# A change to a kernel

A Trainium2 kernel in raw Bass. Each change is traced through the code before it is run; then its result is given, and at the end why.

## The inputs

From the reference program:

~~~python
kernel_name = 'mk_xattn_ffn_d1_seqx_r8_0c4b07'
~~~

The reference program's inputs, by name, type and shape:

~~~text
x: float32 [4, 256, 256]
ctx_2048: float32 [4, 512, 256]
mask_BxS2_bk0: bool [4, 512]
L0_ffn_w1: float32 [1024, 256]
L0_ffn_w2: float32 [256, 1024]
~~~

## The kernel

This version passes the check below. Parts that the changes do not touch are left out, as marked.

~~~python
from contextlib import ExitStack
import concourse.bass as bass
from concourse import mybir
P = 128
WARM = 7
LN_EPS = 1e-5
Q_EPS = 1e-5
Q_MAX = 127.0
DEV_EPS = Q_EPS * LN_EPS ** 0.5
MASKED = 1e30
ROUND = 12582912.0
BF16_ROUND = 128.0
def attention_and_ffn(nc: bass.Bass, x: bass.AP, ctx: bass.AP, mask: bass.AP, w1: bass.AP,
                      w2: bass.AP, out: bass.AP):
    f32r = mybir.dt.float32r
    f32, bf16, u8 = mybir.dt.float32, mybir.dt.bfloat16, mybir.dt.uint8
    ALU, ACT, AX = mybir.AluOpType, mybir.ActivationFunctionType, mybir.AxisListType
    B, S, D = x.shape
    M = ctx.shape[1]
    F = w1.shape[0]
    TB = S // P
    T = B * TB
    DC = D // P
    MC = M // P
    FC = F // P
    FH = F // 2
    SCALE = 1.0 / float(D) ** 0.5
# ... lines 28 to 33 left out
    with stack:
        def sbuf(name, shape, dtype):
            return stack.enter_context(nc.sbuf_tensor(name, shape, dtype))
        def psum(name, shape, dtype):
            return stack.enter_context(nc.psum_tensor(name, shape, dtype))
        def sem(name):
            return stack.enter_context(nc.semaphore(name))
# ... lines 41 to 55 left out
        gamma = sbuf("gamma", [P, 2], f32)
# ... lines 57 to 93 left out
        hidden = sbuf("hidden", [P, 2, F], f32)
        hidden_max = sbuf("hidden_max", [P, T + 1], f32)
        hscale_root = sbuf("hscale_root", [P, 1], f32)
        hscale = sbuf("hscale", [P, T], f32)
        hmax = sbuf("hmax", [P, T], f32)
        h2_unit = sbuf("h2_unit", [P, T], f32)
        qscale2 = sbuf("qscale2", [P, T], f32)
        oscale = sbuf("oscale", [P, T], f32)
        h2 = sbuf("h2", [P, 2, F], f32)
        q2 = sbuf("q2", [P, 2, F], bf16)
        q2_T = sbuf("q2_T", [P, 2, FC, P], bf16)
        ps_sv = psum("ps_sv", [P, F], f32)
        ps_s, ps_v = ps_sv[:, 0:M], ps_sv[:, FH:F]
        ps_o = psum("ps_o", [P, 512], f32)
        ps_pq = psum("ps_pq", [P, 512], f32)
        ps_in = psum("ps_in", [P, 512], f32)
        ps_h = psum("ps_h", [P, F], f32)
        ps_r = psum("ps_r", [P, 1024], bf16)
        ps_ob = ps_o[:, :].bitcast(bf16)
        ps_in_b = ps_in[:, :].bitcast(bf16)
# ... lines 114 to 120 left out
        exponents = sem("exponents")
        mask_rows_in, validrows_done, validsum_done = sem("mask_rows_in"), sem("validrows_done"), sem("validsum_done")
        identb_done, bias_done, valid_done = sem("identb_done"), sem("bias_done"), sem("valid_done")
        absum_done, wsum_done, gamma_done = sem("absum_done"), sem("wsum_done"), sem("gamma_done")
        invg_done, wround_done = sem("invg_done"), sem("wround_done")
        wint_done, wt_done, wt_copied = sem("wint_done"), sem("wt_done"), sem("wt_copied")
# ... lines 127 to 140 left out
        hscale_done, hidden_done, hmax_done = sem("hscale_done"), sem("hidden_done"), sem("hmax_done")
        h2unit_done, qscale2_done = sem("h2unit_done"), sem("qscale2_done")
        oscale_done, h2_done, q2_done = sem("oscale_done"), sem("h2_done"), sem("q2_done")
        half_h2, half_q2, half_r = sem("half_h2"), sem("half_q2"), sem("half_r")
        half_copied = [sem("half_copied0"), sem("half_copied1")]
        r_done, r_copied, o_done = sem("r_done"), sem("r_copied"), sem("o_done")
        out_ready, stored = sem("out_ready"), sem("stored")
        def h_bank(t):
            if t < T - 3:
                return ps_h, t
            return (ps_sv, t - 1 if t > T - 3 else 0) if (T - 1 - t) % 2 == 0 else (ps_h, t - 1)
        def r_bank(t):
            if t < T - 3:
                return ps_r, t
            return (ps_in_b, t - 1 if t > T - 3 else 0) if (T - 1 - t) % 2 == 0 else (ps_r, t - 1)
        def o_bank(t):
            if t < T - 4:
                return ps_o, t
            return (ps_pq, t - 1 if t > T - 4 else 0) if (T - 1 - t) % 2 == 1 else (ps_o, t - 1)
        def weight_half(w, half):
            flat = (w1_sb, w2_sb)[w][:, :, :].rearrange("p a b -> p (a b)")
            return flat[:, half * (FC * D // 2):(half + 1) * (FC * D // 2)]
        def weight_T_half(w, half):
            if w == 0:
                return w1_T[:, half, :]
            return w2_T[:, half * (FC // 2):(half + 1) * (FC // 2), :].rearrange("p a b -> p (a b)")
        block = stack.enter_context(nc.Block())
        @block.sync
        def _(sp):
            def load_x(b):
                sp.dma_start(x_sb[:, b * TB:(b + 1) * TB, :], x_d[b]).then_inc(x_in[b], 16)
            def load_ctx(b):
                sp.dma_start(ctx_sb[:, b], ctx_d[b]).then_inc(ctx_in[b], 16)
            sp.dma_start(x_sb[:, 0], x_d[0, :, 0]).then_inc(x_tile_in, 16)
            sp.dma_start(x_sb[:, 1:TB], x_d[0, :, 1:TB]).then_inc(x_in[0], 16)
            sp.dma_start(ctx_sb[:, 0, 0:MC // 2], ctx_d[0, :, 0:MC // 2]).then_inc(ctx_half_in, 16)
            sp.dma_start(ctx_sb[:, 0, MC // 2:MC], ctx_d[0, :, MC // 2:MC]).then_inc(ctx_in[0], 16)
            sp.dma_start(mask_sb[:], mask.partition_broadcast(P)).then_inc(mask_in, 16)
            sp.dma_start(mask_rows[:], mask.rearrange("b (p c) -> p b c", c=MC)).then_inc(mask_rows_in, 16)
            load_x(1)
            sp.dma_start(w1_sb[:, 0:FC // 2], w1_d[:, 0:FC // 2]).then_inc(w1_half_in, 16)
            load_ctx(1)
            sp.dma_start(w1_sb[:, FC // 2:FC], w1_d[:, FC // 2:FC]).then_inc(w1_in, 16)
            load_x(2)
            sp.dma_start(w2_sb[:], w2_d).then_inc(w2_in, 16)
            load_ctx(2)
            for b in range(3, B):
                load_x(b)
                load_ctx(b)
            for t in range(T):
                b, i = divmod(t, TB)
                sp.wait_ge(out_ready, t + 1)
                sp.dma_start(out_d[b, :, i, :], x_sb[:, t, :]).then_inc(stored, 16)
            sp.wait_ge(stored, 16 * T)
        @block.tensor
        def _(pe):
            def x_transposes(b):
                pe.wait_ge(xn_done, TB * (b + 1))
                if b == 1:
                    pe.wait_ge(xt_copied, TB)
                else:
                    pe.wait_ge(ctlo_done, DC * b)
                for dc in range(DC):
                    for i in range(TB):
                        at = (dc * TB + i) * P
                        last = nc.tensor.transpose(ps_in[:, at:at + P],
                                                   xn[:, b * TB + i, dc * P:(dc + 1) * P], ident[:])
                last.then_inc(xt_done, TB)
            def x_tile_transposes(i):
                pe.wait_ge(xn_done, i + 1)
                for dc in range(DC):
                    last = nc.tensor.transpose((ps_in, ps_pq)[i][:, dc * P:(dc + 1) * P], xn[:, i, dc * P:(dc + 1) * P], ident[:])
                last.then_inc(xt_done, 1)
            def warm_up(n):
                pe.wait_ge(ones_done, 1)
                for _ in range(n):
                    nc.tensor.matmul(ps_pq[:, 0:P], ones[:], ones[:], start=True, stop=True)
            def ctx_transposes(b, dc, bank):
                pe.wait_ge(ctx_in[b], 16)
                if b == 1:
                    pe.wait_ge(ct_copied, DC)
                for c in range(MC):
                    last = nc.tensor.transpose(bank[:, c * P:(c + 1) * P],
                                               ctx_sb[:, b, c, dc * P:(dc + 1) * P], ident[:])
                last.then_inc(ct_done, 1)
# ... lines 226 to 253 left out
            def readout(t):
                b = t // TB
                pe.wait_ge(p_copied, t + 1)
                if t >= 1:
                    pe.wait_ge(x1_done, t)
                for c in range(MC):
                    last = nc.tensor.matmul(ps_v[:, 0:D], probs_T[:, t % 2, c * P:(c + 1) * P],
                                            ctx_sb[:, b, c, :], start=(c == 0), stop=(c == MC - 1))
                last.then_inc(v_done, 1)
            def q1_transposes(t):
                pe.wait_ge(q1_done, t + 1)
                pe.wait_ge(p_copied, min(t + 3, T))
                if t == T - 1:
                    pe.wait_ge(q_copied, T - 1)
                for dc in range(DC):
                    last = nc.tensor.transpose(ps_pq[:, dc * P:(dc + 1) * P],
                                               q1[:, t % 2, dc * P:(dc + 1) * P], ident[:])
                last.then_inc(q_done, 1)
            def first_product(t):
                pe.wait_ge(q_copied, t + 1)
                bank, before = h_bank(t)
                if t == 0:
                    pe.wait_ge(wt_copied, 2)
                    pe.wait_ge(gamma_done, 2)
                elif before:
                    pe.wait_ge(hidden_done, before)
                else:
                    pe.wait_ge(x1_done, T)
                for n in range(2):
                    for dc in range(DC):
                        last = nc.tensor.matmul(bank[:, n * FH:(n + 1) * FH], q1_T[:, t, dc, :],
                                                w1_T[:, dc, n * FH:(n + 1) * FH],
                                                start=(dc == 0), stop=(dc == DC - 1))
                    if n == 1 or t == T - 1:
                        last.then_inc(h_done, 1)
            def q2_transposes(t):
                pe.wait_ge(q2_done, t + 1)
                bank, before = r_bank(t)
                if t == 0:
                    pe.wait_ge(wt_copied, 4)
                elif before:
                    pe.wait_ge(r_copied, before)
                else:
                    pe.wait_ge(xt_copied, B)
                for j in range(FC):
                    last = nc.tensor.transpose(bank[:, j * P:(j + 1) * P],
                                               q2[:, t % 2, j * P:(j + 1) * P], ident_b[:])
                last.then_inc(r_done, 1)
            def second_product(t):
                pe.wait_ge(r_copied, t + 1)
                bank, before = o_bank(t)
                if before:
                    pe.wait_ge(out_ready, before)
                elif t > 0:
                    pe.wait_ge(q_copied, T)
                for j in range(FC):
                    last = nc.tensor.matmul(bank[:, 0:D], q2_T[:, t % 2, j, :], w2_T[:, j, :],
                                            start=(j == 0), stop=(j == FC - 1))
                last.then_inc(o_done, 1)
            def q2_transposes_half(n):
                t = T - 1
                pe.wait_ge(half_q2, n + 1)
                pe.wait_ge(r_copied, t - 1 + n)
                for jj in range(FC // 2):
                    j = n * (FC // 2) + jj
                    last = nc.tensor.transpose((ps_in_b, ps_r)[n][:, jj * P:(jj + 1) * P],
                                               q2[:, t % 2, j * P:(j + 1) * P], ident_b[:])
                last.then_inc(half_r, 1)
            def second_product_half(n):
# ... lines 323 to 330 left out
                if n == 1:
                    last.then_inc(o_done, 1)
            def weight_sum(w):
                pe.wait_ge(absum_done, 2 * w + 2)
                if w == 0:
                    pe.wait_ge(ones_done, 1)
                    pe.wait_ge(ctlo_done, DC)
                for half in range(2):
                    last = nc.tensor.matmul(ps_h[:, w * FH:w * FH + 1], ones[:], w_abs_sum[:, 2 * w + half:2 * w + half + 1],
                                            start=(half == 0), stop=(half == 1))
                last.then_inc(wsum_done, 1)
# ... lines 342 to 380 left out
            for t in range(T - 1):
# ... lines 382 to 397 left out
                if t >= 2:
                    q1_transposes(t - 2)
                if nxt:
                    pe.wait_ge(ctlo_done, DC * (nxt - 1) + 1)
                    ctx_transposes(nxt, 1, ps_in)
                readout(t)
                if t >= 4:
                    q2_transposes(t - 4)
                if nxt:
                    x_transposes(nxt)
                if t >= 3:
                    first_product(t - 3)
            prob_transposes(T - 1)
            second_product(T - 6)
            first_product(T - 4)
            readout(T - 1)
            q1_transposes(T - 3)
            first_product(T - 3)
            q1_transposes(T - 2)
            q2_transposes(T - 5)
            q1_transposes(T - 1)
            first_product(T - 2)
            first_product(T - 1)
            q2_transposes(T - 4)
            second_product(T - 5)
            q2_transposes(T - 3)
            second_product(T - 4)
            q2_transposes(T - 2)
            second_product(T - 3)
            q2_transposes_half(0)
# ... lines 428 to 432 left out
        def _(act):
            def ctx_copy(b, dc, bank):
                act.wait_ge(ct_done, DC * b + dc + 1)
                if b >= 3:
                    act.wait_ge(s_done, TB * (b - 1))
                dst = ctx_T_hi[:, b % 2, dc, :] if b else ctx_T0[:, dc, :]
                nc.scalar.activation(dst, bank, ACT.Copy).then_inc(ct_copied, 1)
            def x_copy(b):
                act.wait_ge(xt_done, TB * (b + 1))
                if b >= 3:
                    act.wait_ge(s_done, TB * (b - 1))
                nc.scalar.activation(xn_T_hi[:, b % 2].rearrange("p a b c -> p (a b c)"), ps_in[:],
                                     ACT.Copy).then_inc(xt_copied, TB)
            def softmax_exp(t):
                act.wait_ge(negs_done, t + 1)
                if t >= 2:
                    act.wait_ge(p_done, t - 1)
                nc.scalar.activation(probs[:, t % 2], neg_s[:, t % 2], ACT.Exp, bias=neg_max[:, t:t + 1],
                                     scale=-1.0, accum_out=prob_sum[:, t:t + 1]).then_inc(probs_done, 1)
            def probs_copy(t):
                act.wait_ge(p_done, t + 1)
                if t >= 2:
                    act.wait_ge(v_done, t - 1)
                nc.scalar.activation(probs_T[:, t % 2], ps_pq[:], ACT.Copy).then_inc(p_copied, 1)
            def square(t):
                act.wait_ge(hidden_done, t + 1)
                act.wait_ge(hscale_done, t + 1)
                if t >= 2:
                    act.wait_ge(q2_done, t - 1)
                nc.scalar.activation(h2[:, t % 2], hidden[:, t % 2], ACT.Square,
                                     scale=hscale[:, t:t + 1]).then_inc(h2_done, 1)
            def deviation(t):
                act.wait_ge(negmean_done, t + 1)
                if t >= 2:
                    act.wait_ge(q1_done, t - 1)
                nc.scalar.activation(dev[:, t % 2], x1[:, t], ACT.Identity,
                                     bias=neg_mean[:, t:t + 1]).then_inc(dev_done, 1)
            def deviation_squares(t):
                act.wait_ge(negmean_done, t + 1)
                if t >= 1:
                    act.wait_ge(sqsum_done, t)
                nc.scalar.activation(dev_sq[:], x1[:, t], ACT.Square, bias=neg_mean[:, t:t + 1],
                                     accum_out=dev_sqsum[:, t:t + 1]).then_inc(sqsum_done, 1)
            def q1_copy(t):
                act.wait_ge(q_done, t + 1)
                nc.scalar.activation(q1_T[:, t].rearrange("p a b -> p (a b)"), ps_pq[:, 0:D], ACT.Copy,
                                     bias=-ROUND).then_inc(q_copied, 1)
            def square_half(n):
                t = T - 1
                act.wait_ge(hidden_done, t + 1 + n)
                act.wait_ge(hscale_done, t + 1)
                act.wait_ge(q2_done, t - 1)
                nc.scalar.activation(h2[:, t % 2, n * FH:(n + 1) * FH], hidden[:, t % 2, n * FH:(n + 1) * FH],
                                     ACT.Square, scale=hscale[:, t:t + 1]).then_inc(half_h2, 1)
            def q2_copy(t):
                act.wait_ge(r_done, t + 1)
                if t >= 2:
                    act.wait_ge(o_done, t - 1)
                nc.scalar.activation(q2_T[:, t % 2].rearrange("p a b -> p (a b)"), r_bank(t)[0][:, :], ACT.Copy,
                                     bias=-BF16_ROUND).then_inc(r_copied, 1)
            def q2_copy_first_half():
                act.wait_ge(half_r, 1)
                act.wait_ge(o_done, T - 2)
                nc.scalar.activation(q2_T[:, (T - 1) % 2, 0:FC // 2].rearrange("p a b -> p (a b)"),
                                     ps_in_b[:, 0:FH], ACT.Copy, bias=-BF16_ROUND).then_inc(half_copied[0], 1)
            def weight_abs_sum(w, half):
                at = 2 * w + half
                act.wait_ge(w2_in if w else w1_in if half else w1_half_in, 16)
                if at:
                    act.wait_ge(absum_done, at)
                nc.scalar.activation(w_abs[:], weight_half(w, half), ACT.Abs,
                                     accum_out=w_abs_sum[:, at:at + 1]).then_inc(absum_done, 1)
            def weight_copy(w):
                act.wait_ge(wt_done, 2 * w + 2)
                nc.scalar.activation(weight_T_half(w, 1), ps_ob, ACT.Sign).then_inc(wt_copied, 1)
            ctx_copy(0, 0, ps_h[:, 0:FH])
            weight_abs_sum(0, 0)
# ... lines 510 to 512 left out
            for t in range(T - 1):
                if t >= 1:
                    deviation(t - 1)
                    deviation_squares(t - 1)
                nxt = t // TB + 1 if t >= TB and t % TB == 0 and t // TB + 1 < B else 0
                if nxt:
                    ctx_copy(nxt, 0, ps_in[:])
                probs_copy(t)
                if t >= 4:
                    square(t - 4)
                if t == 0:
                    x_copy(1)
                if t == 3 or t == 4:
                    weight_copy(t - 3)
                if nxt:
                    ctx_copy(nxt, 1, ps_in[:])
# ... lines 529 to 531 left out
                if t == 0:
                    weight_abs_sum(0, 1)
                if t == 1:
                    weight_abs_sum(1, 1)
                if t >= 2:
                    q1_copy(t - 2)
                if t >= 4:
                    q2_copy(t - 4)
                if nxt:
                    x_copy(nxt)
            deviation(T - 2)
            deviation_squares(T - 2)
            probs_copy(T - 1)
            square(T - 5)
            square(T - 4)
            q1_copy(T - 3)
            deviation(T - 1)
            deviation_squares(T - 1)
            q1_copy(T - 2)
            q1_copy(T - 1)
            q2_copy(T - 5)
            square(T - 3)
            square(T - 2)
            q2_copy(T - 4)
            q2_copy(T - 3)
            square_half(0)
            square_half(1)
            q2_copy_first_half()
        @block.vector
        def _(dve):
            def ln1_statistics(lo, hi):
                dve.wait_ge(x_in[lo // TB] if lo else x_tile_in, 16)
                for t in range(lo, hi):
                    nc.vector.bn_stats(ln1_stats[:, t], x_sb[:, t]).then_inc(ln1_st, 1)
                for t in range(lo, hi):
                    dve.wait_ge(ln1_st, t + 1)
                    nc.vector.bn_aggr(ln1_mv[:, :, t], ln1_stats[:, t]).then_inc(ln1_ag, 1)
            def x_tile_copy(i):
                dve.wait_ge(xt_done, i + 1)
                nc.vector.tensor_copy(xn_T0[:, i].rearrange("p a b -> p (a b)"),
                                      (ps_in, ps_pq)[i][:, 0:D]).then_inc(xt_copied, 1)
# ... lines 573 to 582 left out
            def validity_of_partitions():
                dve.wait_ge(mask_rows_in, 16)
                nc.vector.tensor_reduce(valid_rows[:], mask_rows[:], AX.X, ALU.max).then_inc(validrows_done, 1)
            def validity():
                dve.wait_ge(validsum_done, 1)
                nc.vector.tensor_scalar(any_valid[:], ps_o[:, 0:B], 1.0, None, ALU.min).then_inc(valid_done, 1)
            def ctx_low(b, dc, bank):
                dve.wait_ge(ct_copied, DC * b + dc + 1)
                nc.vector.tensor_tensor(ctx_T_lo[:, b % 2, dc, :], bank, ctx_T_hi[:, b % 2, dc, :],
                                        ALU.subtract).then_inc(ctlo_done, 1)
            def x_low(b):
                dve.wait_ge(xt_copied, TB * (b + 1))
                nc.vector.tensor_tensor(xn_T_lo[:, b % 2].rearrange("p a b c -> p (a b c)"), ps_in[:],
                                        xn_T_hi[:, b % 2].rearrange("p a b c -> p (a b c)"),
                                        ALU.subtract).then_inc(xtlo_done, 1)
            def reciprocal_sum(t):
                dve.wait_ge(probs_done, t + 1)
                nc.vector.reciprocal(recip_sum[:, t:t + 1], prob_sum[:, t:t + 1]).then_inc(recip_done, 1)
            def inverse_sum(t):
                b = t // TB
                dve.wait_ge(recip_done, t + 1)
                if t == 0:
                    dve.wait_ge(valid_done, 1)
                nc.vector.tensor_tensor(inv_sum[:, t:t + 1], recip_sum[:, t:t + 1], any_valid[:, b:b + 1],
                                        ALU.mult).then_inc(invsum_done, 1)
            def residual(t):
                dve.wait_ge(invsum_done, t + 1)
                dve.wait_ge(v_done, t + 1)
                nc.vector.scalar_tensor_tensor(out=x1[:, t], in0=ps_v[:, 0:D], scalar=inv_sum[:, t:t + 1],
                                               in1=x_sb[:, t], op0=ALU.mult, op1=ALU.add,
                                               accum_out=x1_sum[:, t:t + 1]).then_inc(x1_done, 1)
            def negative_mean(t):
                dve.wait_ge(x1_done, t + 1)
                nc.vector.tensor_scalar(neg_mean[:, t:t + 1], x1_sum[:, t:t + 1], -1.0 / D, None,
                                        ALU.mult).then_inc(negmean_done, 1)
            def deviation_max(t):
                dve.wait_ge(dev_done, t + 1)
                nc.vector.tensor_reduce(dev_max[:, t:t + 1], dev[:, t % 2], AX.X, ALU.max,
                                        apply_absolute_value=True).then_inc(devmax_done, 1)
            def first_unit(t):
                dve.wait_ge(devmax_done, t + 1)
                nc.vector.tensor_scalar(dev_unit[:, t:t + 1], dev_max[:, t:t + 1], DEV_EPS, 1.0 / Q_MAX,
                                        ALU.max, ALU.mult).then_inc(devunit_done, 1)
            def first_inverse(t):
                dve.wait_ge(devunit_done, t + 1)
                nc.vector.reciprocal(qscale1[:, t:t + 1], dev_unit[:, t:t + 1]).then_inc(qscale1_done, 1)
            def quantise1(t):
                dve.wait_ge(qscale1_done, t + 1)
                if t >= 2:
                    dve.wait_ge(q_done, t - 1)
                nc.vector.tensor_scalar(q1[:, t % 2], dev[:, t % 2], qscale1[:, t:t + 1], ROUND,
                                        ALU.mult, ALU.add).then_inc(q1_done, 1)
            def second_max(t):
                dve.wait_ge(hidden_done, t + 1)
                dve.wait_ge(hscale_done, t + 1)
                nc.vector.tensor_scalar(hmax[:, t:t + 1], hidden_max[:, t:t + 1], hscale[:, t:t + 1],
                                        Q_MAX ** -0.5, ALU.mult, ALU.mult).then_inc(hmax_done, 1)
            def second_unit(t):
                dve.wait_ge(hmax_done, t + 1)
                nc.vector.tensor_scalar(h2_unit[:, t:t + 1], hmax[:, t:t + 1], hmax[:, t:t + 1], Q_EPS / Q_MAX,
                                        ALU.mult, ALU.max).then_inc(h2unit_done, 1)
            def second_inverse(t):
                dve.wait_ge(h2unit_done, t + 1)
                nc.vector.reciprocal(qscale2[:, t:t + 1], h2_unit[:, t:t + 1]).then_inc(qscale2_done, 1)
            def relu_and_max(t):
                dve.wait_ge(h_done, t + 1)
                if t >= 2:
                    dve.wait_ge(h2_done, t - 1)
                nc.vector.tensor_scalar(hidden[:, t % 2], h_bank(t)[0][:, :], 0.0, 0.0, ALU.max, ALU.max,
                                        accum_out=hidden_max[:, t:t + 1]).then_inc(hidden_done, 1)
            def relu_and_max_half(n):
                t = T - 1
                dve.wait_ge(h_done, t + 1 + n)
                dve.wait_ge(h2_done, t - 1)
                nc.vector.tensor_scalar(hidden[:, t % 2, n * FH:(n + 1) * FH],
                                        h_bank(t)[0][:, n * FH:(n + 1) * FH], 0.0, 0.0, ALU.max, ALU.max,
                                        accum_out=hidden_max[:, t + n:t + n + 1]).then_inc(hidden_done, 1)
            def second_max_of_halves():
                t = T - 1
                dve.wait_ge(hidden_done, t + 2)
                dve.wait_ge(hroot_done, 1)
                nc.vector.tensor_scalar(hmax[:, t:t + 1], hidden_max[:, t:t + 1], hidden_max[:, t + 1:t + 2],
                                        hscale_root[:], ALU.max, ALU.mult).then_inc(hmax_done, 1)
            def output(t):
                dve.wait_ge(o_done, t + 1)
                dve.wait_ge(oscale_done, t + 1)
                nc.vector.scalar_tensor_tensor(out=x_sb[:, t], in0=o_bank(t)[0][:, 0:D], scalar=oscale[:, t:t + 1],
                                               in1=x1[:, t], op0=ALU.mult, op1=ALU.add).then_inc(out_ready, 1)
            def quantise2_half(n):
                t = T - 1
                dve.wait_ge(half_h2, n + 1)
                dve.wait_ge(qscale2_done, t + 1)
                dve.wait_ge(r_done, t - 1)
                nc.vector.tensor_scalar(q2[:, t % 2, n * FH:(n + 1) * FH], h2[:, t % 2, n * FH:(n + 1) * FH],
                                        qscale2[:, t:t + 1], BF16_ROUND, ALU.mult,
                                        ALU.add).then_inc(half_q2, 1)
            def q2_copy(t):
                dve.wait_ge(r_done, t + 1)
                dve.wait_ge(o_done, t - 1)
                nc.vector.tensor_scalar(q2_T[:, t % 2].rearrange("p a b -> p (a b)"), r_bank(t)[0][:, :],
                                        BF16_ROUND, None, ALU.subtract).then_inc(r_copied, 1)
            def q2_copy_second_half():
                t = T - 1
                dve.wait_ge(half_r, 2)
                dve.wait_ge(o_done, t - 1)
                nc.vector.tensor_scalar(q2_T[:, t % 2, FC // 2:FC].rearrange("p a b -> p (a b)"), ps_r[:, 0:FH],
                                        BF16_ROUND, None, ALU.subtract).then_inc(half_copied[1], 1)
            def weight_scale(w):
                count = float(D * F)
                g = gamma[:, w:w + 1]
                dve.wait_ge(wsum_done, w + 1)
                nc.vector.tensor_scalar(g, ps_h[:, w * FH:w * FH + 1], 1.0 / count, Q_EPS, ALU.mult,
                                        ALU.add).then_inc(gamma_done, 1)
                dve.wait_ge(gamma_done, w + 1)
                nc.vector.reciprocal(inv_gamma[:, w:w + 1], g).then_inc(invg_done, 1)
            def weight_integers(w, half):
                flat = (w1_int, w2_int)[w][:, :, :].rearrange("p a b -> p (a b)")
                dve.wait_ge(wround_done, 2 * w + half + 1)
                nc.vector.tensor_scalar(flat[:, half * (FC * D // 2):(half + 1) * (FC * D // 2)],
                                        weight_half(w, half), ROUND, None, ALU.subtract).then_inc(wint_done, 1)
            def weight_copy(w):
                dve.wait_ge(wt_done, 2 * w + 1)
                nc.vector.tensor_scalar(weight_T_half(w, 0), ps_r[:], -1.0, 1.0, ALU.max,
                                        ALU.min).then_inc(wt_copied, 1)
# ... lines 707 to 711 left out
            for t in range(TB):
                dve.wait_ge(ln1_rs, t + 1)
                nc.vector.tensor_scalar(xn[:, t], x_sb[:, t], ln1_mv[:, 0, t:t + 1], ln1_rstd[:, t:t + 1],
                                        ALU.subtract, ALU.mult).then_inc(xn_done, 1)
            validity_of_partitions()
            x_tile_copy(0)
# ... lines 718 to 725 left out
            for t in range(T - 1):
                nxt = t // TB + 1 if t >= TB and t % TB == 0 and t // TB + 1 < B else 0
                reciprocal_sum(t)
                if nxt:
                    ctx_low(nxt, 0, ps_in[:])
                if t >= 4:
                    second_unit(t - 4)
                if t >= 1:
                    first_unit(t - 1)
                inverse_sum(t)
                if t >= 4:
                    second_inverse(t - 4)
                if t >= 1:
                    first_inverse(t - 1)
                    quantise1(t - 1)
                mask_and_max(t + 1)
                if t == 3 or t == 4:
                    weight_copy(t - 3)
# ... lines 744 to 757 left out
                if t >= 5:
                    output(t - 5)
                if t == 0 or t == 2:
                    ln1_statistics((t // 2 + 2) * TB, (t // 2 + 3) * TB)
                if t >= 3:
                    relu_and_max(t - 3)
                    second_max(t - 3)
                deviation_max(t)
            reciprocal_sum(T - 1)
            second_unit(T - 5)
            first_unit(T - 2)
            inverse_sum(T - 1)
            first_inverse(T - 2)
            relu_and_max(T - 4)
            residual(T - 1)
            second_inverse(T - 5)
            negative_mean(T - 1)
            quantise1(T - 2)
            output(T - 6)
            deviation_max(T - 1)
            second_max(T - 4)
            first_unit(T - 1)
            first_inverse(T - 1)
            second_unit(T - 4)
            quantise1(T - 1)
            second_inverse(T - 4)
            relu_and_max(T - 3)
            second_max(T - 3)
            second_unit(T - 3)
            relu_and_max(T - 2)
            second_inverse(T - 3)
            second_max(T - 2)
            second_unit(T - 2)
            second_inverse(T - 2)
            output(T - 5)
# ... lines 793 to 806 left out
        def _(pool):
            def ln1_rstd_of(lo, hi):
                pool.wait_ge(ln1_ag, hi)
                nc.gpsimd.tensor_scalar(ln1_ve[:, lo:hi], ln1_mv[:, 1, lo:hi], 1.0, LN_EPS, ALU.mult,
                                        ALU.add).then_inc(ln1_ep, hi - lo)
                pool.wait_ge(ln1_ep, hi)
                nc.gpsimd.tensor_tensor(ln1_rstd[:, lo:hi], ln1_ve[:, lo:hi], neg_half[:, 0:hi - lo],
                                        ALU.pow).then_inc(ln1_rs, hi - lo)
            def ln1_apply(b):
                pool.wait_ge(ln1_rs, TB * (b + 1))
                for n, t in enumerate(range(b * TB, (b + 1) * TB)):
                    nc.gpsimd.tensor_scalar(ln1_shift[:, t:t + 1], ln1_mv[:, 0, t:t + 1],
                                            ln1_rstd[:, t:t + 1], -1.0, ALU.mult,
                                            ALU.mult).then_inc(ln1_sh, 1)
                for n, t in enumerate(range(b * TB, (b + 1) * TB)):
                    pool.wait_ge(ln1_sh, (b - 1) * TB + n + 1)
                    nc.gpsimd.tensor_scalar(xn[:, t], x_sb[:, t], ln1_rstd[:, t:t + 1],
                                            ln1_shift[:, t:t + 1], ALU.mult, ALU.add).then_inc(xn_done, 1)
            def rstd2(t):
                pool.wait_ge(sqsum_done, t + 1)
                nc.gpsimd.tensor_scalar(ln2_ve[:, t:t + 1], dev_sqsum[:, t:t + 1], 1.0 / D, LN_EPS, ALU.mult,
                                        ALU.add).then_inc(ln2_ep, 1)
                pool.wait_ge(ln2_ep, t + 1)
                nc.gpsimd.tensor_tensor(ln2_rstd[:, t:t + 1], ln2_ve[:, t:t + 1], neg_half[:, 0:1],
                                        ALU.pow).then_inc(ln2_rs, 1)
            def hidden_scale(t):
                pool.wait_ge(devunit_done, t + 1)
                pool.wait_ge(ln2_rs, t + 1)
                pool.wait_ge(gamma_done, 1)
                nc.gpsimd.tensor_scalar(hscale[:, t:t + 1], dev_unit[:, t:t + 1], ln2_rstd[:, t:t + 1],
                                        gamma[:, 0:1], ALU.mult, ALU.mult).then_inc(hscale_done, 1)
            def last_hidden_scale():
                pool.wait_ge(hscale_done, T)
                nc.gpsimd.tensor_scalar(hscale_root[:], hscale[:, T - 1:T], Q_MAX ** -0.5, 1.0,
                                        ALU.mult, ALU.mult).then_inc(hroot_done, 1)
            def output_scale(t):
                pool.wait_ge(h2unit_done, t + 1)
                pool.wait_ge(gamma_done, 2)
                nc.gpsimd.tensor_scalar(oscale[:, t:t + 1], h2_unit[:, t:t + 1], gamma[:, 1:2], 1.0,
                                        ALU.mult, ALU.mult).then_inc(oscale_done, 1)
            def quantise2(t):
                pool.wait_ge(h2_done, t + 1)
                pool.wait_ge(qscale2_done, t + 1)
                if t >= 2:
                    pool.wait_ge(r_done, t - 1)
                nc.gpsimd.tensor_scalar(q2[:, t % 2], h2[:, t % 2], qscale2[:, t:t + 1], BF16_ROUND,
                                        ALU.mult, ALU.add).then_inc(q2_done, 1)
            def weight_round(w, half):
                pool.wait_ge(invg_done, w + 1)
                pool.wait_ge(absum_done, 2 * w + half + 1)
                part = weight_half(w, half)
                nc.gpsimd.tensor_scalar(part, part, inv_gamma[:, w:w + 1], ROUND, ALU.mult,
                                        ALU.add).then_inc(wround_done, 1)
            nc.gpsimd.memset(ident[:], 0.0).then_inc(ident_zero, 1)
            nc.gpsimd.memset(neg_half[:], -0.5).then_inc(exponents, 1)
            pool.wait_ge(exponents, 1)
            pool.wait_ge(ident_zero, 1)
            nc.gpsimd.affine_select(out=ident[:], in_=ident[:], compare_op=ALU.not_equal, fill=1.0, base=0,
                                    pattern=[[-1, P]], channel_multiplier=1).then_inc(ident_done, 1)
            for t in range(TB):
                ln1_rstd_of(t, t + 1)
            pool.wait_ge(mask_in, 16)
            for b in range(B):
                nc.gpsimd.tensor_scalar(mask_bias[:, b].rearrange("q (c p) -> q c p", c=MC),
                                        mask_sb[:, b].rearrange("q (p c) -> q c p", c=MC),
                                        MASKED, -MASKED, ALU.mult, ALU.add).then_inc(bias_done, 1)
                if b == 0:
                    ln1_rstd_of(TB, 2 * TB)
                    ln1_apply(1)
            for t in range(T - 1):
                if t == 0 or t == 3:
                    b = 2 if t == 0 else 3
                    ln1_rstd_of(b * TB, (b + 1) * TB)
                    ln1_apply(b)
                if t >= 4:
                    output_scale(t - 4)
                    quantise2(t - 4)
                if t >= 1:
                    rstd2(t - 1)
                if t >= 1:
                    hidden_scale(t - 1)
                if t == 1 or t == 2:
                    weight_round(t - 1, 0)
                    weight_round(t - 1, 1)
            rstd2(T - 2)
            quantise2(T - 5)
            output_scale(T - 5)
            quantise2(T - 4)
            output_scale(T - 4)
            hidden_scale(T - 2)
            rstd2(T - 1)
            hidden_scale(T - 1)
            quantise2(T - 3)
            output_scale(T - 3)
            last_hidden_scale()
# ... lines 902 to 904 left out
_INS = ["x", "ctx_2048", "mask_BxS2_bk0", "L0_ffn_w1", "L0_ffn_w2"]
_OUTS = [((4, 256, 256), "float32")]
def kernel(**inputs):
# ... lines 908 to 913 left out
    for name in _INS:
        a = _np.ascontiguousarray(inputs[name])
        arrays[f"in_{name}_dram"] = a
        args.append(nc.dram_tensor(f"in_{name}_dram", a.shape, _mybir.dt.from_np(a.dtype), kind="ExternalInput").ap())
    for i, (shape, dtype) in enumerate(_OUTS):
        dt = _mybir.dt.from_np(_np.dtype(dtype))
        args.append(nc.dram_tensor(f"out_{i}_dram", shape, dt, kind="ExternalOutput").ap())
# ... lines 921 to 924 left out
~~~

## The check

Each version is built for the chip and then run in the instruction-level simulator with its race detector on. The run must end, and the outputs must be finite and agree with the reference within bounds. A version can fail by a data race, a semaphore race, a deadlock, NaN or inf, wrong values, a read of memory that it has not written, or a refusal by the build. The simulator fills memory that was never written with NaN and refuses most reads of bytes that still belong to an earlier tile. The race detector takes semaphore waits and drains, with what follows from them, as order. Queue order serves between TensorE's matmuls and transposes, except in the row-tile case below; on another engine it does not order a compute instruction's write after an earlier compute instruction's read, whatever the distance. It also counts as data races, when nothing orders them, two engines on one PSUM bank and 32-partition quadrant, reads included; two matmuls from different row tiles of one tiling mode into one bank and quadrant; and two Pool instructions in which different Q7 cores both read or both write the same 16 partitions, the cores being counted from each operand's start partition. A wait on an engine's compute instruction covers its earlier compute instructions. Most reads of SBUF or PSUM bytes last written under another tensor's name are refused, padding included.

## Change 1, to the kernel above

~~~diff
--- before.py
+++ after.py
@@ -10,9 +10,10 @@
 MASKED = 1e30
 ROUND = 12582912.0
 BF16_ROUND = 128.0
+TURNED = 5
 def attention_and_ffn(nc: bass.Bass, x: bass.AP, ctx: bass.AP, mask: bass.AP, w1: bass.AP,
                       w2: bass.AP, out: bass.AP):
-    f32r = mybir.dt.float32r
+    f32r, i16 = mybir.dt.float32r, mybir.dt.int16
     f32, bf16, u8 = mybir.dt.float32, mybir.dt.bfloat16, mybir.dt.uint8
     ALU, ACT, AX = mybir.AluOpType, mybir.ActivationFunctionType, mybir.AxisListType
     B, S, D = x.shape
@@ -102,6 +103,12 @@
         h2 = sbuf("h2", [P, 2, F], f32)
         q2 = sbuf("q2", [P, 2, F], bf16)
         q2_T = sbuf("q2_T", [P, 2, FC, P], bf16)
+        hscale_inv = sbuf("hscale_inv", [P, TURNED], f32)
+        unit_floor = sbuf("unit_floor", [P, TURNED], f32)
+        unit_scaled = sbuf("unit_scaled", [P, TURNED], f32)
+        neg_one = sbuf("neg_one", [P, 1], f32)
+        q2_i = sbuf("q2_i", [P, 2, F], i16)
+        q2_Ti = sbuf("q2_Ti", [P, 2, FC, P], i16)
         ps_sv = psum("ps_sv", [P, F], f32)
         ps_s, ps_v = ps_sv[:, 0:M], ps_sv[:, FH:F]
         ps_o = psum("ps_o", [P, 512], f32)
@@ -145,14 +152,14 @@
         half_copied = [sem("half_copied0"), sem("half_copied1")]
         r_done, r_copied, o_done = sem("r_done"), sem("r_copied"), sem("o_done")
         out_ready, stored = sem("out_ready"), sem("stored")
+        hinv_done, floor_done, scaled_done = sem("hinv_done"), sem("floor_done"), sem("scaled_done")
+        q2_turned, q2_cast_done = sem("q2_turned"), sem("q2_cast_done")
         def h_bank(t):
             if t < T - 3:
                 return ps_h, t
             return (ps_sv, t - 1 if t > T - 3 else 0) if (T - 1 - t) % 2 == 0 else (ps_h, t - 1)
         def r_bank(t):
-            if t < T - 3:
-                return ps_r, t
-            return (ps_in_b, t - 1 if t > T - 3 else 0) if (T - 1 - t) % 2 == 0 else (ps_r, t - 1)
+            return ps_in_b if t == TURNED else ps_r
         def o_bank(t):
             if t < T - 4:
                 return ps_o, t
@@ -187,10 +194,21 @@
             for b in range(3, B):
                 load_x(b)
                 load_ctx(b)
-            for t in range(T):
+            def turn_q2(t):
+                sp.wait_ge(h2_done, t + 1)
+                if t >= 2:
+                    sp.wait_ge(q2_cast_done, t - 1)
+                sp.dma_start_transpose(q2_Ti[:, t % 2], q2_i[:, t % 2]).then_inc(q2_turned, 16)
+            def store(t):
                 b, i = divmod(t, TB)
                 sp.wait_ge(out_ready, t + 1)
                 sp.dma_start(out_d[b, :, i, :], x_sb[:, t, :]).then_inc(stored, 16)
+            turn_q2(0)
+            turn_q2(1)
+            for t in range(T):
+                store(t)
+                if t + 2 < TURNED:
+                    turn_q2(t + 2)
             sp.wait_ge(stored, 16 * T)
         @block.tensor
         def _(pe):
@@ -287,20 +305,21 @@
                     if n == 1 or t == T - 1:
                         last.then_inc(h_done, 1)
             def q2_transposes(t):
-                pe.wait_ge(q2_done, t + 1)
-                bank, before = r_bank(t)
-                if t == 0:
-                    pe.wait_ge(wt_copied, 4)
-                elif before:
-                    pe.wait_ge(r_copied, before)
-                else:
+                pe.wait_ge(q2_done, t + 1 - TURNED)
+                bank = r_bank(t)
+                if bank is ps_in_b:
                     pe.wait_ge(xt_copied, B)
                 for j in range(FC):
                     last = nc.tensor.transpose(bank[:, j * P:(j + 1) * P],
                                                q2[:, t % 2, j * P:(j + 1) * P], ident_b[:])
                 last.then_inc(r_done, 1)
             def second_product(t):
-                pe.wait_ge(r_copied, t + 1)
+                if t < TURNED:
+                    pe.wait_ge(q2_cast_done, t + 1)
+                else:
+                    pe.wait_ge(r_copied, t + 1 - TURNED)
+                if t == 0:
+                    pe.wait_ge(wt_copied, 4)
                 bank, before = o_bank(t)
                 if before:
                     pe.wait_ge(out_ready, before)
@@ -313,7 +332,7 @@
             def q2_transposes_half(n):
                 t = T - 1
                 pe.wait_ge(half_q2, n + 1)
-                pe.wait_ge(r_copied, t - 1 + n)
+                pe.wait_ge(r_copied, t - 1 + n - TURNED)
                 for jj in range(FC // 2):
                     j = n * (FC // 2) + jj
                     last = nc.tensor.transpose((ps_in_b, ps_r)[n][:, jj * P:(jj + 1) * P],
@@ -401,8 +420,6 @@
                     pe.wait_ge(ctlo_done, DC * (nxt - 1) + 1)
                     ctx_transposes(nxt, 1, ps_in)
                 readout(t)
-                if t >= 4:
-                    q2_transposes(t - 4)
                 if nxt:
                     x_transposes(nxt)
                 if t >= 3:
@@ -414,11 +431,9 @@
             q1_transposes(T - 3)
             first_product(T - 3)
             q1_transposes(T - 2)
-            q2_transposes(T - 5)
             q1_transposes(T - 1)
             first_product(T - 2)
             first_product(T - 1)
-            q2_transposes(T - 4)
             second_product(T - 5)
             q2_transposes(T - 3)
             second_product(T - 4)
@@ -457,10 +472,15 @@
             def square(t):
                 act.wait_ge(hidden_done, t + 1)
                 act.wait_ge(hscale_done, t + 1)
-                if t >= 2:
-                    act.wait_ge(q2_done, t - 1)
                 nc.scalar.activation(h2[:, t % 2], hidden[:, t % 2], ACT.Square,
                                      scale=hscale[:, t:t + 1]).then_inc(h2_done, 1)
+            def square_to_integers(t):
+                act.wait_ge(hidden_done, t + 1)
+                act.wait_ge(qscale2_done, t + 1)
+                if t >= 2:
+                    act.wait_ge(q2_turned, 16 * (t - 1))
+                nc.scalar.activation(q2_i[:, t % 2], hidden[:, t % 2], ACT.Square,
+                                     scale=qscale2[:, t:t + 1]).then_inc(h2_done, 1)
             def deviation(t):
                 act.wait_ge(negmean_done, t + 1)
                 if t >= 2:
@@ -481,14 +501,13 @@
                 t = T - 1
                 act.wait_ge(hidden_done, t + 1 + n)
                 act.wait_ge(hscale_done, t + 1)
-                act.wait_ge(q2_done, t - 1)
+                act.wait_ge(q2_done, t - 1 - TURNED)
                 nc.scalar.activation(h2[:, t % 2, n * FH:(n + 1) * FH], hidden[:, t % 2, n * FH:(n + 1) * FH],
                                      ACT.Square, scale=hscale[:, t:t + 1]).then_inc(half_h2, 1)
             def q2_copy(t):
-                act.wait_ge(r_done, t + 1)
-                if t >= 2:
-                    act.wait_ge(o_done, t - 1)
-                nc.scalar.activation(q2_T[:, t % 2].rearrange("p a b -> p (a b)"), r_bank(t)[0][:, :], ACT.Copy,
+                act.wait_ge(r_done, t + 1 - TURNED)
+                act.wait_ge(o_done, t - 1)
+                nc.scalar.activation(q2_T[:, t % 2].rearrange("p a b -> p (a b)"), r_bank(t)[:, :], ACT.Copy,
                                      bias=-BF16_ROUND).then_inc(r_copied, 1)
             def q2_copy_first_half():
                 act.wait_ge(half_r, 1)
@@ -519,7 +538,7 @@
                     ctx_copy(nxt, 0, ps_in[:])
                 probs_copy(t)
                 if t >= 4:
-                    square(t - 4)
+                    square_to_integers(t - 4)
                 if t == 0:
                     x_copy(1)
                 if t == 3 or t == 4:
@@ -535,24 +554,20 @@
                     weight_abs_sum(1, 1)
                 if t >= 2:
                     q1_copy(t - 2)
-                if t >= 4:
-                    q2_copy(t - 4)
                 if nxt:
                     x_copy(nxt)
             deviation(T - 2)
             deviation_squares(T - 2)
             probs_copy(T - 1)
-            square(T - 5)
-            square(T - 4)
+            square_to_integers(T - 5)
+            square_to_integers(T - 4)
             q1_copy(T - 3)
             deviation(T - 1)
             deviation_squares(T - 1)
             q1_copy(T - 2)
             q1_copy(T - 1)
-            q2_copy(T - 5)
             square(T - 3)
             square(T - 2)
-            q2_copy(T - 4)
             q2_copy(T - 3)
             square_half(0)
             square_half(1)
@@ -632,13 +647,23 @@
                     dve.wait_ge(q_done, t - 1)
                 nc.vector.tensor_scalar(q1[:, t % 2], dev[:, t % 2], qscale1[:, t:t + 1], ROUND,
                                         ALU.mult, ALU.add).then_inc(q1_done, 1)
+            def cast_q2(t):
+                dve.wait_ge(q2_turned, 16 * (t + 1))
+                if t >= 2:
+                    dve.wait_ge(o_done, t - 1)
+                nc.vector.tensor_copy(q2_T[:, t % 2], q2_Ti[:, t % 2]).then_inc(q2_cast_done, 1)
+            def second_reach(t):
+                dve.wait_ge(hidden_done, t + 1)
+                dve.wait_ge(floor_done, t + 1)
+                nc.vector.tensor_scalar(h2_unit[:, t:t + 1], hidden_max[:, t:t + 1], Q_MAX ** -0.5,
+                                        unit_floor[:, t:t + 1], ALU.mult, ALU.max).then_inc(h2unit_done, 1)
             def second_max(t):
                 dve.wait_ge(hidden_done, t + 1)
                 dve.wait_ge(hscale_done, t + 1)
                 nc.vector.tensor_scalar(hmax[:, t:t + 1], hidden_max[:, t:t + 1], hscale[:, t:t + 1],
                                         Q_MAX ** -0.5, ALU.mult, ALU.mult).then_inc(hmax_done, 1)
             def second_unit(t):
-                dve.wait_ge(hmax_done, t + 1)
+                dve.wait_ge(hmax_done, t + 1 - TURNED)
                 nc.vector.tensor_scalar(h2_unit[:, t:t + 1], hmax[:, t:t + 1], hmax[:, t:t + 1], Q_EPS / Q_MAX,
                                         ALU.mult, ALU.max).then_inc(h2unit_done, 1)
             def second_inverse(t):
@@ -672,14 +697,14 @@
                 t = T - 1
                 dve.wait_ge(half_h2, n + 1)
                 dve.wait_ge(qscale2_done, t + 1)
-                dve.wait_ge(r_done, t - 1)
+                dve.wait_ge(r_done, t - 1 - TURNED)
                 nc.vector.tensor_scalar(q2[:, t % 2, n * FH:(n + 1) * FH], h2[:, t % 2, n * FH:(n + 1) * FH],
                                         qscale2[:, t:t + 1], BF16_ROUND, ALU.mult,
                                         ALU.add).then_inc(half_q2, 1)
             def q2_copy(t):
-                dve.wait_ge(r_done, t + 1)
+                dve.wait_ge(r_done, t + 1 - TURNED)
                 dve.wait_ge(o_done, t - 1)
-                nc.vector.tensor_scalar(q2_T[:, t % 2].rearrange("p a b -> p (a b)"), r_bank(t)[0][:, :],
+                nc.vector.tensor_scalar(q2_T[:, t % 2].rearrange("p a b -> p (a b)"), r_bank(t)[:, :],
                                         BF16_ROUND, None, ALU.subtract).then_inc(r_copied, 1)
             def q2_copy_second_half():
                 t = T - 1
@@ -729,12 +754,10 @@
                 if nxt:
                     ctx_low(nxt, 0, ps_in[:])
                 if t >= 4:
-                    second_unit(t - 4)
+                    second_inverse(t - 4)
                 if t >= 1:
                     first_unit(t - 1)
                 inverse_sum(t)
-                if t >= 4:
-                    second_inverse(t - 4)
                 if t >= 1:
                     first_inverse(t - 1)
                     quantise1(t - 1)
@@ -761,28 +784,30 @@
                     ln1_statistics((t // 2 + 2) * TB, (t // 2 + 3) * TB)
                 if t >= 3:
                     relu_and_max(t - 3)
-                    second_max(t - 3)
+                    second_reach(t - 3)
                 deviation_max(t)
+                if t >= 4:
+                    cast_q2(t - 4)
             reciprocal_sum(T - 1)
-            second_unit(T - 5)
+            second_inverse(T - 5)
             first_unit(T - 2)
             inverse_sum(T - 1)
             first_inverse(T - 2)
             relu_and_max(T - 4)
+            second_reach(T - 4)
             residual(T - 1)
-            second_inverse(T - 5)
+            second_inverse(T - 4)
             negative_mean(T - 1)
             quantise1(T - 2)
             output(T - 6)
             deviation_max(T - 1)
-            second_max(T - 4)
             first_unit(T - 1)
             first_inverse(T - 1)
-            second_unit(T - 4)
             quantise1(T - 1)
-            second_inverse(T - 4)
+            cast_q2(T - 5)
             relu_and_max(T - 3)
             second_max(T - 3)
+            cast_q2(T - 4)
             second_unit(T - 3)
             relu_and_max(T - 2)
             second_inverse(T - 3)
@@ -835,6 +860,14 @@
                 pool.wait_ge(gamma_done, 1)
                 nc.gpsimd.tensor_scalar(hscale[:, t:t + 1], dev_unit[:, t:t + 1], ln2_rstd[:, t:t + 1],
                                         gamma[:, 0:1], ALU.mult, ALU.mult).then_inc(hscale_done, 1)
+            def floor_of_unit(t):
+                pool.wait_ge(hscale_done, t + 1)
+                pool.wait_ge(exponents, 2)
+                nc.gpsimd.tensor_tensor(hscale_inv[:, t:t + 1], hscale[:, t:t + 1], neg_one[:],
+                                        ALU.pow).then_inc(hinv_done, 1)
+                pool.wait_ge(hinv_done, t + 1)
+                nc.gpsimd.tensor_scalar(unit_floor[:, t:t + 1], hscale_inv[:, t:t + 1], (Q_EPS / Q_MAX) ** 0.5, 1.0,
+                                        ALU.mult, ALU.mult).then_inc(floor_done, 1)
             def last_hidden_scale():
                 pool.wait_ge(hscale_done, T)
                 nc.gpsimd.tensor_scalar(hscale_root[:], hscale[:, T - 1:T], Q_MAX ** -0.5, 1.0,
@@ -844,11 +877,18 @@
                 pool.wait_ge(gamma_done, 2)
                 nc.gpsimd.tensor_scalar(oscale[:, t:t + 1], h2_unit[:, t:t + 1], gamma[:, 1:2], 1.0,
                                         ALU.mult, ALU.mult).then_inc(oscale_done, 1)
+            def squared_output_scale(t):
+                pool.wait_ge(h2unit_done, t + 1)
+                pool.wait_ge(hscale_done, t + 1)
+                pool.wait_ge(gamma_done, 2)
+                nc.gpsimd.tensor_scalar(unit_scaled[:, t:t + 1], h2_unit[:, t:t + 1], hscale[:, t:t + 1], 1.0,
+                                        ALU.mult, ALU.mult).then_inc(scaled_done, 1)
+                pool.wait_ge(scaled_done, t + 1)
+                nc.gpsimd.tensor_scalar(oscale[:, t:t + 1], unit_scaled[:, t:t + 1], unit_scaled[:, t:t + 1],
+                                        gamma[:, 1:2], ALU.mult, ALU.mult).then_inc(oscale_done, 1)
             def quantise2(t):
                 pool.wait_ge(h2_done, t + 1)
                 pool.wait_ge(qscale2_done, t + 1)
-                if t >= 2:
-                    pool.wait_ge(r_done, t - 1)
                 nc.gpsimd.tensor_scalar(q2[:, t % 2], h2[:, t % 2], qscale2[:, t:t + 1], BF16_ROUND,
                                         ALU.mult, ALU.add).then_inc(q2_done, 1)
             def weight_round(w, half):
@@ -859,6 +899,7 @@
                                         ALU.add).then_inc(wround_done, 1)
             nc.gpsimd.memset(ident[:], 0.0).then_inc(ident_zero, 1)
             nc.gpsimd.memset(neg_half[:], -0.5).then_inc(exponents, 1)
+            nc.gpsimd.memset(neg_one[:], -1.0).then_inc(exponents, 1)
             pool.wait_ge(exponents, 1)
             pool.wait_ge(ident_zero, 1)
             nc.gpsimd.affine_select(out=ident[:], in_=ident[:], compare_op=ALU.not_equal, fill=1.0, base=0,
@@ -879,20 +920,19 @@
                     ln1_rstd_of(b * TB, (b + 1) * TB)
                     ln1_apply(b)
                 if t >= 4:
-                    output_scale(t - 4)
-                    quantise2(t - 4)
+                    squared_output_scale(t - 4)
                 if t >= 1:
                     rstd2(t - 1)
                 if t >= 1:
                     hidden_scale(t - 1)
+                    if t - 1 < TURNED:
+                        floor_of_unit(t - 1)
                 if t == 1 or t == 2:
                     weight_round(t - 1, 0)
                     weight_round(t - 1, 1)
             rstd2(T - 2)
-            quantise2(T - 5)
-            output_scale(T - 5)
-            quantise2(T - 4)
-            output_scale(T - 4)
+            squared_output_scale(T - 5)
+            squared_output_scale(T - 4)
             hidden_scale(T - 2)
             rstd2(T - 1)
             hidden_scale(T - 1)
~~~

### Trace

1. Diff, in order.
- Constants: TURNED = 5, i16. SBUF: hscale_inv, unit_floor, unit_scaled, neg_one, q2_i, q2_Ti. Semaphores: hinv_done, floor_done, scaled_done, q2_turned, q2_cast_done. r_bank returns a bank only.
- SP: turn_q2 by DMA transpose, interleaved with the stores.
- PE: q2_transposes only for tiles 5, 6 and the halves; second_product waits q2_cast_done for t < 5; wt_copied 4 moves there.
- ACT: square_to_integers for tiles 0..4; q2_copy only for 5; counts shifted by TURNED.
- DVE: cast_q2, second_reach; second_max and second_unit only from tile 5; reordered tail.
- Pool: floor_of_unit, squared_output_scale; quantise2 from tile 5; a second `exponents` memset.

2. Sizes. The output is (4, 256, 256), so B=4, TB=2, T=8, D=256, DC=2. The 512-column PSUM uses give FH=512, F=1024, FC=8. T-3 = 5 = TURNED. q2_i and q2_Ti are 4 KiB per partition each. The complete SBUF total cannot be formed because declarations are left out.

3. Arithmetic. `second_reach` makes u = max(hidden_max/sqrt(127), sqrt(Q_EPS/127)/hscale), and qscale2 = 1/u. Square with that scale gives 127(h/max)^2 when unclamped, the old q2. `squared_output_scale` gives (u*hscale)^2*gamma, the old h2_unit*gamma. hscale is positive through DEV_EPS. The float-to-int16 conversion must round to nearest to match the removed magic-number rounding; the Trainium skill does not say how ScalarE rounds there. Values lie in 0..127, and bf16 holds those integers exactly.

4. Transpose operands. Source [128, 1024], destination [128, 8, 128], 2-byte elements, issued from SP, destination in SBUF. The Trainium skill's DMA page allows the plain transpose on SP with 2-byte data and a partition count that is a multiple of 16. The desired layout is q2_Ti[p,j,i] = q2_i[i,128j+p]. All transposes visible here share one SP stream, so the two-stream corruption warning is not triggered by these lines.

5. Shifted counts. Tiles 5 and 6 raise q2_done, r_done and r_copied to 1 and 2. q2_transposes(5) waits q2_done 1 and (6) waits 2. ACT `q2_copy(5)` waits r_done 1 and o_done 4. `square_half` waits q2_done 1, freeing h2 slot 1. `quantise2_half` waits r_done 1. The half transposes wait r_copied 1 and 2, matching ps_in_b and ps_r. hmax_done is 1 for tile 5, 2 for 6, 3 for the halves. These agree. The unprinted DVE call of q2_copy for tile 6 is not judged.

6. Are the removed waits missed? square(5), square(6) and quantise2(5), (6) are the first users of the two h2 and q2 slots, so no predecessor is there. second_product(0) now waits wt_copied 4, which covers w2_T, ps_o and, because it precedes q2_transposes(6) on PE, ps_r. q2_transposes(5) keeps its wait for ps_in_b. `xt_copied, B` is 4 although xt_copied ends at 8; tile 6 and 7 scores, left out, precede it on PE, and this wait is unchanged.

7. Slot reuse. sq(t) on q2_i waits `q2_turned, 16 * (t - 1)`, so t=2 waits 16 and t=4 waits 48. turn(t) on q2_Ti waits q2_cast_done t-1, the cast of t-2. cast(t) on q2_T waits o_done t-1, the product of t-2. Counts are right provided each count identifies its DMA.

8. Deadlock? turn(2) sits behind store(0), which needs out_ready 1; output(0) runs in DVE trip 5, and cast(2) is in trip 6. turn(3) needs out_ready 2 from trip 6, before tail cast(3). turn(4) needs out_ready 3 from output(2), printed before cast(3). PE product 2 needs cast(2) and output(1), both in trip 6. first_product(7) needs relu(5), after cast(3), which needs only turn(3) and o_done 2. No cycle appears in the printed lines.

9. New Pool reads. neg_one is covered by `pool.wait_ge(exponents, 2)`; both memsets are on Pool. hscale_inv and unit_scaled each have a wait before the read. Each operand spans the same partitions, so the Q7 cores align.

10. Does a q2_turned count identify its DMA? All five transposes increment one semaphore by 16. The Trainium skill's DMA page says completion is not FIFO per issuing engine, and that with two DMAs in flight on one semaphore the later one's increments can fill the earlier one's count. So each turn(t+1) has to issue after turn(t) has landed.

11. turn(1): needs h2_done 2, from sq(1), which needs qscale2_done 2, second_inverse(1) in DVE trip 5. cast(0), waiting 16, ends DVE trip 4. Ordered. turn(2): second_inverse(2) in trip 6 follows cast(1) in trip 5. Ordered. turn(3): second_inverse(3), the tail `second_inverse(T - 5)`, follows cast(2), the end of trip 6. Ordered.

12. turn(4): sq(4) needs qscale2_done 5, `second_inverse(T - 4)`, which stands after residual(7) and well before `cast_q2(T - 5)`. That chain does not include cast(3). Its other gates: sq(4) waits q2_turned 48, which is turn(2); turn(4) waits q2_cast_done 3, which is cast(2); store(2) waits out_ready 3, output(2), also printed before cast(3). SP itself has no wait on q2_turned. Nothing requires turn(3) to have landed.

13. Consequence: turn(3) and turn(4) can be in flight together, each adding up to 16. cast(3) waits `q2_turned >= 64`, from 48. Early parts of turn(4) can complete that count while an engine of turn(3) is still writing q2_Ti slot 1. The wait can be met by different increments. The unsafe read of q2_Ti follows from the same hole.

14. Forecast: arithmetic, slots and shifted counts hold, and no deadlock shows. The structural fault is the shared q2_turned at tiles 3 and 4, where the cast chain that ordered earlier pairs is broken by the tail order. A semaphore race is expected first; int16 rounding and treatment of same-queue DMA completions remain as uncertainty.

Verdict before the run: it fails with a semaphore race (chance of passing: 30 in 100).

### Result

The version failed with a semaphore race.

~~~text
SemaphoreRace: DVE (I-1064) waits for semaphore $187 q2_turned >= 64, which can be met by SP (I-80) (incremented it to 64) and also by SP (I-85) (incremented it to 80): on hardware the wait may pass after either.
~~~

## Trying a fix

Steps 10 to 13 found it: DVE I-1064 is `cast_q2(3)`, waiting for 64; SP I-80 is `turn_q2(3)` and I-85 is `turn_q2(4)`. The repair can make each turn issue only after its predecessor landed; a wait inside `turn_q2` covers every pair without delaying other engines' orders.

~~~diff
--- before.py
+++ after.py
@@ -197,4 +197,6 @@
             def turn_q2(t):
                 sp.wait_ge(h2_done, t + 1)
+                if t >= 1:
+                    sp.wait_ge(q2_turned, 16 * t)
                 if t >= 2:
                     sp.wait_ge(q2_cast_done, t - 1)
~~~

With `16 * t` waited for on SP, turn 4 issues only once q2_turned has reached 64, so its increments come after those that `cast_q2(3)` counts. The wait needs only the previous transpose, which is already issued, so it adds no cycle. No space or count changes. The remaining risk is a fault hidden until now: the int16 rounding in `square_to_integers`, the layout of the transpose, or an order in left-out lines. Chance of passing: 79 in 100.

The patched version passed the check.

The run confirms the patch: the race is gone and no second fault showed; it was not run on a chip. It cures the fault, because turn(4) issues only after turn(3) has landed. It gives up the overlap of those two transposes, and stores behind the wait on SP are held too. For turn(1) to turn(3) the wait repeats an order that the casts already gave, so only the pair of turn(3) and turn(4) needed it. The int16 path is kept.

## Why change 1 failed

The deciding rule is on the Trainium skill's DMA page: completion is not FIFO per issuing engine, and two DMAs in flight on one semaphore can fill each other's count. A chip could therefore pass the wait and read stale `q2_Ti` slot 1; the harm is real, though not run there.

Before the change no DMA stood on this path: TensorE transposed these tiles and r_done counted them, in the order of one engine.

The trace in hindsight. Steps 10 to 13 decided it and hold: step 11 orders turn(1), turn(2) and turn(3) behind the casts of tiles 0, 1 and 2, and step 12 finds that chain missing for turn(4).

The patched version keeps the int16 squares, the transposes and the shifted counts, so its pass settles layout (step 4) and deadlock (step 8) for the check, and rounding (step 3) only as far as the outputs stay within the check's bounds. Step 2 left the SBUF total open and step 5 the call of `q2_copy` for tile 6, both on left-out lines; the pass closes both for the check.

To carry over. When DMAs that rotate through buffer slots share one completion semaphore, check for each count that a wait takes that no DMA beyond that count can issue before a wait has seen the full count. DMAs that are only waited for together, by their total, need no such order. Redo this for the loop tail, where a reordered instruction can break the chain that held inside the loop.
